# A change to a kernel

A Trainium2 kernel in raw Bass. Each change is traced through the code before it is run; then its result is given, and at the end why.

## The inputs

The reference program's inputs, by name, type and shape:

~~~text
x: float32 [4, 512, 512]
ctx_1024: float32 [4, 512, 256]
g_xattn: float32 [1]
g_ffn: float32 [1]
L0_xattn_in_proj_w: float32 [512, 256]
L0_xattn_conv_w: float32 [512, 4]
L0_xattn_conv_b: float32 [512]
L0_xattn_x_proj_w: float32 [48, 512]
L0_xattn_dt_proj_w: float32 [512, 16]
L0_xattn_dt_proj_b: float32 [512]
L0_xattn_A_log: float32 [512, 16]
L0_xattn_D: float32 [512]
L0_ffn_w_ln1: float32 [512]
L0_ffn_wq: float32 [512, 512]
L0_ffn_bq: float32 [512]
L0_ffn_wk: float32 [512, 512]
L0_ffn_bk: float32 [512]
L0_ffn_wv: float32 [512, 512]
L0_ffn_bv: float32 [512]
L0_ffn_wo: float32 [512, 512]
L0_ffn_w_ln2: float32 [512]
L0_ffn_w_router: float32 [512, 8]
L0_ffn_w_gate_e: float32 [8, 512, 352]
L0_ffn_w_up_e: float32 [8, 512, 352]
L0_ffn_w_down_e: float32 [8, 352, 512]
L0_ffn_w_sh_gate: float32 [512, 1408]
L0_ffn_w_sh_up: float32 [512, 1408]
L0_ffn_w_sh_down: float32 [1408, 512]
L0_ffn_w_sh_eg: float32 [512, 1]
~~~

## The kernel

This version passes the check below. Parts that the changes do not touch are left out, as marked.

~~~python
import numpy as np
from contextlib import ExitStack
import concourse.bass as bass
from concourse import mybir
B, L, H = 4, 512, 512
DC = 256
DI, NS, DR = 512, 16, 16
TAPS = 4
NH, HD = 16, 32
NE, EI = 8, 352
NU = 12
P = 128
T4 = L // P
KC = H // P
HB = 2
TH = HB * T4
CW = [128, 128, 96]
NCH = len(CW)
NG = HB
GW = KC * 2 * EI
DW = NCH * H
ROUTE = 10
MASKED = -3.0e38
def build(nc, x_in, ctx_in, gates_in, w_in_in, chan_in, xproj_in, dtproj_in, watt_in, bqk_in,
# ... lines 25 to 29 left out
    ds = bass.ds
    SCALE = float(HD) ** -0.5
    ctx = ExitStack()
    with ctx:
        def sem(name):
            return ctx.enter_context(nc.semaphore(name))
# ... lines 36 to 40 left out
        xs = keep("xs", [P, B * T4, H])
        ident = keep("ident", [P, P])
# ... lines 43 to 45 left out
        chan = keep("chan", [P, T4, TAPS + 3 + NS])
        aneg = keep("aneg", [P, T4, NS])
        gates = keep("gates", [P, 2])
        tg = keep("tg", [P, 4])
        tgq = keep("tgq", [P, 1])
        mhalf, eps5, eps6, mone, perh = [keep(n, [P, T4]) for n in ("mhalf", "eps5", "eps6", "mone", "perh")]
        tick = keep("tick", [P, 1])
        wln = keep("wln", [P, 2, KC])
        cmb = keep("cmb", [P, B * T4, NU])
# ... lines 55 to 57 left out
        wah = mid("wah", [P, KC, 4 * H], f32r)
        wal = mid("wal", [P, KC, 4 * H], f32r)
# ... lines 60 to 95 left out
        h1h = att("h1h", [P, KC, L], f32r)
        h1l = att("h1l", [P, KC, L], f32r)
        QK = att("QK", [P, 2 * T4, L])
        V = att("V", [P, T4, H])
# ... lines 100 to 105 stand in the diff
        ri = att("ri", [P, T4, NH])
        cn = att("cn", [P, H])
        cth = att("cth", [P, KC, P], f32r)
        ctl = att("ctl", [P, KC, P], f32r)
# ... lines 110 to 126 left out
        exa = arena(s3)
        wgr = exa("wgr", [P, GW])
        wdr = exa("wdr", [P, DW])
        wgh = exa("wgh", [P, KC, 2 * EI], f32r)
        wgl = exa("wgl", [P, KC, 2 * EI], f32r)
        wdh = exa("wdh", [P, NCH, H], f32r)
        wdl = exa("wdl", [P, NCH, H], f32r)
        fah = exa("fah", [P, NCH, HB * L], f32r)
        fal = exa("fal", [P, NCH, HB * L], f32r)
# ... lines 136 to 141 stand in the diff
        A45 = pb("A45", [P, 2, L])
        A67 = pb("A67", [P, 2, L])
        bank = [t[:, k, :] for t in (A01, A23, A45, A67) for k in range(2)]
        Q = bank[0:4]
        DA = bank[4:6]
        HT = bank[6:8]
        SB = [A01, A23]
# ... lines 149 to 154 stand in the diff
        consts = sem("consts")
        scanw_in = [sem(f"scan_weights_loaded{h}") for h in range(2)]
        ddiag_s = sem("ddiag_made")
        rows_made = sem("rows_of_constants_made")
        z_bn, z_mv, z_norm, z_n, z_t, z_done = [sem("z_" + n) for n in
                                                ("stats", "meanvar", "norm", "normed", "tanh", "done")]
        xp_mm, cv_init, cv_tap, u_t, u_done = [sem(n) for n in
                                               ("inproj_ready", "conv_started", "conv_tap", "u_tanh", "u_done")]
        xd_mm, xd_ready, b_stored = sem("xdbl_product"), sem("xdbl_ready"), sem("b_stored")
        bb_in = [sem("b_rows_loaded0"), sem("b_rows_loaded1")]
        ct_mm, ct_ready = sem("c_transposed"), sem("c_ready")
        dt_mm, dt_abs, dt_rel, dt_e, dt_l, dl_done, du_done = [sem("delta_" + n) for n in
                                                               ("product", "abs", "relu", "exp", "log", "done", "times_u")]
        yi_mm, yi_done, zT_ready = sem("du_term_product"), sem("y_started"), sem("z_transposed")
        dA_ready, gb_ready, scan_done = sem("decay_ready"), sem("input_ready"), sem("scan_done")
        hT_ready, y_acc, y_z, x1_done = sem("states_transposed"), sem("y_added"), sem("y_gated"), sem("x1_done")
        wraw_in, wah_done, wal_done = sem("att_weights_loaded"), sem("att_weights_hi"), sem("att_weights_lo")
# ... lines 172 to 187 left out
        gt, gt_e, gt_t, att_done = sem("gating_step"), sem("gating_exp"), sem("gating_tanh"), sem("attention_done")
        wg_in, wd_in = sem("gate_up_loaded"), sem("down_loaded")
        wgh_s, wgl_s, wdh_s, wdl_s = sem("gate_up_hi"), sem("gate_up_lo"), sem("down_hi"), sem("down_lo")
# ... lines 191 to 196 stand in the diff
        C_SC = 8
        C_HT = 8
        C_YA = 4
        C_GB = 4
        C_WL = 1
        C_DA = 8
        C2 = 2
        C1 = 1
# ... lines 205 to 216 stand in the diff
            e.wait_ge(h2l_kept, T4 * HB * (half + 1))
        def experts_ended(e, half):
            e.wait_ge(d_acc, NU * TH * (half + 1) + C_DA)
        @block.sync
        def _(sp):
# ... lines 222 to 227 left out
            def scan_stage(half):
                if half:
                    experts_ended(sp, half - 1)
                sp.dma_start(cT[:], ctx_in[half]).then_inc(ctx_in_s[half], 16)
                for dst, src in ((w_in[:], w_in_in), (xproj[:], xproj_in), (dtproj[:], dtproj_in)):
                    sp.dma_start(dst, src).then_inc(scanw_in[half], 16)
                if half == 0:
                    load_consts()
                    for h in range(2):
                        sp.dma_start(xs[:, h * TH:(h + 1) * TH, :], x_in[h]).then_inc(x_in_s[h], 16)
                with sp.Fori(HB * half, HB * half + HB) as g:
                    for c in range(KC // HB):
                        sp.wait_ge(wal_done, (KC // HB) * g + c + C_WL)
                        sp.dma_start(wraw[:], watt_in[:, (g - HB * half) * (KC // HB) + c, :]
                                     ).then_inc(wraw_in, 16)
                    sp.wait_ge(xd_ready, g + 1)
                    sp.dma_start(b_scratch[g], xd[DR:DR + NS, :]).then_inc(b_stored, 16)
                    with sp.Fori(0, NS // NL) as i:
                        sp.wait_ge(b_stored, 16 * g + 16 + C_BST)
                        for s in range(2):
                            sp.wait_ge(gb_ready, NS * g + NL * i + 2 * s - 2 + C_GB)
                            sp.dma_start(BB[:, s], b_scratch[g, ds(NL * i + 2 * s, 2), :]
                                         .partition_broadcast(P)).then_inc(bb_in[s], 16)
            def attention_stage(half):
                scan_ended(sp, half)
# ... lines 253 to 270 stand in the diff
        @block.tensor
        def _(pe):
            pe.sem_inc(hT_ready, C_HT)
# ... lines 274 to 284 left out
            def scan_stage(half):
# ... lines 286 to 290 left out
                with pe.Fori(HB * half, HB * half + HB) as g:
# ... lines 292 to 328 left out
                    with pe.Fori(0, NS // NL) as i:
                        for n in range(NL):
                            step = NS * g + NL * i + n
                            pe.wait_ge(scan_done, T4 * step + T4 + C_SC)
                            for tt in range(T4):
                                pe.wait_ge(y_acc, T4 * step + tt - 1 + C_YA)
                                for et in range(T4):
                                    mm = nc.tensor.transpose(HT[tt % 2][:, et * P:(et + 1) * P],
                                                             HS[:, n % 2, et, tt * P:(tt + 1) * P], ident[:])
                                mm.then_inc(hT_ready, 1)
            def attention_stage(half):
                scan_ended(pe, half)
# ... lines 341 to 346 stand in the diff
                    pe.wait_ge(a_hp, T4 * g + T4)
                    for k in range(KC):
                        for tt in range(T4):
                            mm = nc.tensor.transpose(bank[k][:, tt * P:(tt + 1) * P],
# ... lines 351 to 374 left out
                    def scores(u):
                        i, hpair = divmod(u, NH // 2)
                        W = P * (i + 1)
# ... lines 378 to 449 left out
                            finish(u // 8 - 1, (1, 2, 4, 6).index(u % 8))
                    weigh(31)
                    for step in range(4):
# ... lines 453 to 471 stand in the diff
                            pe.wait_ge(f_al, NG * NCH * k + NCH * (tt // T4 + 1) + C2)
                        pe.wait_ge(d_acc, TH * k + tt - 1 + C_DA)
                        split_product(FD[tt % 2],
# ... lines 475 to 482 stand in the diff
        def _(act):
            for s in (qb_ready, ex_done, f_ah):
                act.sem_inc(s, C2)
# ... lines 486 to 497 left out
            def scan_stage(half):
# ... lines 499 to 501 left out
                with act.Fori(HB * half, HB * half + HB) as g:
# ... lines 503 to 544 left out
                    with act.Fori(0, NS // NL) as i:
                        for n in range(NL):
                            step = NS * g + NL * i + n
                            for et in range(T4):
                                act.wait_ge(scan_done, T4 * step + et - 1 + C_SC)
                                nc.scalar.activation(DA[et % 2], DL[:, et, :], ACT.Exp,
                                                     scale=aneg[:, et, ds(NL * i + n, 1)]).then_inc(dA_ready, 1)
            def attention_stage(half):
# ... lines 553 to 558 stand in the diff
                    act.wait_ge(att_done, g + C1)
                    for tt in range(T4):
                        nc.scalar.activation(XL[:, tt, :], xs[:, ds(T4 * g + tt, 1), :], ACT.Identity,
                                             bias=ast[:, 2, tt:tt + 1], scale=ast[:, 1, tt:tt + 1]
# ... lines 563 to 577 left out
                    def probs(u):
                        i, hpair = divmod(u, NH // 2)
                        W = P * (i + 1)
# ... lines 581 to 588 left out
                    def copy_even(u):
                        W = P * (u // (NH // 2) + 1)
# ... lines 591 to 618 left out
                    for step in range(3):
                        finish(3, step)
                    act.wait_ge(gt, GT * g + 2)
                    nc.scalar.activation(pr[:, 1], pr[:, 0], ACT.Exp).then_inc(gt_e, 1)
# ... lines 623 to 656 stand in the diff
        def _(dve):
            dve.sem_inc(x1_done, C_X1)
            dve.sem_inc(scan_done, C_SC)
            dve.sem_inc(y_acc, C_YA)
# ... lines 661 to 666 stand in the diff
                for t in range(T4):
                    nc.vector.bn_stats(six[:, t, :], rows[:, ds(T4 * g + t, 1), :]).then_inc(s_six, 1)
                dve.wait_ge(s_six, (T4 + 1) * g + T4)
                nc.vector.memset(tick[:], 0.0).then_inc(s_six, 1)
                for t in range(T4):
                    nc.vector.bn_aggr(two[:, t, :], six[:, t, :]).then_inc(s_two, 1)
            def scan_stage(half):
# ... lines 674 to 681 left out
                with dve.Fori(HB * half, HB * half + HB) as g:
# ... lines 683 to 729 left out
                    for tt in range(T4):
                        dve.wait_ge(y_z, T4 * g + tt + 1)
                        nc.vector.scalar_tensor_tensor(xs[:, ds(T4 * g + tt, 1), :], YA[:, tt, :], tg[:, 2:3],
                                                       xs[:, ds(T4 * g + tt, 1), :], ALU.mult, ALU.add
                                                       ).then_inc(x1_done, 1)
            def attention_stage(half):
                scan_ended(dve, half)
# ... lines 737 to 742 stand in the diff
                    for k in range(KC):
                        dve.wait_ge(h1_hi, KC * g + k + 1)
                        nc.vector.scalar_tensor_tensor(h1l[:, k, :], bank[k], wln[:, 0, k:k + 1],
# ... lines 746 to 759 left out
                    def row_max(u):
                        W = P * (u // (NH // 2) + 1)
# ... lines 762 to 767 left out
                    def copy_odd(u):
                        W = P * (u // (NH // 2) + 1)
# ... lines 770 to 842 left out
                    step_(nc.vector.tensor_scalar(cmb[:, ds(T4 * g, T4), 0:NE], cc[:, 0], tg[:, 3:4], None, ALU.mult))
                    nc.vector.tensor_copy(cmb[:, ds(T4 * g, T4), NE:NU],
                                          gs[:, 0, :].unsqueeze(2).broadcast_to([P, T4, NU - NE])
# ... lines 846 to 854 stand in the diff
                        nc.vector.scalar_tensor_tensor(fp[rows, s % 2, :], ft[rows, s % 2, :], 1.0,
                                                       FG[s % 2][rows, :], ALU.add, ALU.mult).then_inc(f_p, 1)
                        dve.wait_ge(f_p, S0 + s + 1 + C2)
                        dve.wait_ge(f_ah, S0 + s - 1 + C2)
# ... lines 859 to 878 stand in the diff
            pool.sem_inc(wgl_s, C1)
            pool.sem_inc(wdl_s, C1)
            for row, value in ((mhalf, -0.5), (eps5, 1e-5), (eps6, 1e-6), (mone, -1.0), (perh, 1.0 / H)):
                nc.gpsimd.memset(row[:], value).then_inc(rows_made, 1)
            pool.wait_ge(rows_made, 5)
            def scan_stage(half):
                if half:
                    experts_ended(pool, half - 1)
                with pool.Fori(HB * half, HB * half + HB) as g:
                    pool.wait_ge(z_mv, T4 * g + T4)
                    nc.gpsimd.tensor_tensor(zst[:, 0, :], mv[:, :, 1], eps5[:], ALU.add).then_inc(z_norm, 1)
                    pool.wait_ge(z_norm, 4 * g + 1)
                    nc.gpsimd.tensor_tensor(zst[:, 1, :], zst[:, 0, :], mhalf[:], ALU.pow).then_inc(z_norm, 1)
                    pool.wait_ge(z_norm, 4 * g + 2)
                    nc.gpsimd.tensor_tensor(zst[:, 2, :], mv[:, :, 0], zst[:, 1, :], ALU.mult).then_inc(z_norm, 1)
                    pool.wait_ge(z_norm, 4 * g + 3)
                    nc.gpsimd.tensor_tensor(zst[:, 3, :], zst[:, 2, :], mone[:], ALU.mult).then_inc(z_norm, 1)
                    for c in range(KC // HB):
                        q = (KC // HB) * g + c
                        pool.wait_ge(wah_done, q + 1)
                        k = (g - HB * half) * (KC // HB) + c
                        nc.gpsimd.tensor_tensor(wal[:, ds(k, 1), :], wraw[:].unsqueeze(1),
                                                wah[:, ds(k, 1), :].bitcast(f32),
                                                ALU.subtract).then_inc(wal_done, 1)
                    with pool.Fori(0, NS // NL) as i:
                        pool.wait_ge(du_done, g + 1)
                        pool.wait_ge(yi_done, T4 * g + T4)
                        for n in range(NL):
                            step = NS * g + NL * i + n
                            if n % 2 == 0:
                                pool.wait_ge(bb_in[n // 2], 16 * ((NS // NL) * g + i + 1))
                            pool.wait_ge(scan_done, T4 * step - T4 + C_SC)
                            nc.gpsimd.tensor_tensor(GB[:, n % 2], DU[:],
                                                    BB[:, n // 2, n % 2, :].unsqueeze(1).broadcast_to([P, T4, L]),
                                                    ALU.mult).then_inc(gb_ready, 1)
            def attention_stage(half):
                scan_ended(pool, half)
                pool.wait_ge(attc_in[half], 80)
                with pool.Fori(HB * half, HB * half + HB) as g:
# ... lines 918 to 935 left out
                    for i in range(T4):
# ... lines 937 to 947 left out
                        nc.gpsimd.tensor_tensor(h2l[:, :, ds((g - HB * half) * L + i * P, P)], hw[:],
                                                cth[:].bitcast(f32), ALU.subtract).then_inc(h2l_kept, 1)
                        nc.gpsimd.tensor_tensor(ctl[:], hw[:], cth[:].bitcast(f32), ALU.subtract
# ... lines 951 to 973 stand in the diff
    a = {k: np.asarray(v) for k, v in inputs.items()}
    f = np.float32
    def rows(w, k):
# ... lines 977 to 979 left out
    chan = np.concatenate([a["L0_xattn_conv_w"], a["L0_xattn_conv_b"][:, None], a["L0_xattn_dt_proj_b"][:, None],
                           a["L0_xattn_D"][:, None], a["L0_xattn_A_log"]], axis=1)
# ... lines 982 to 1021 left out
    b_scratch = nc.dram_tensor("b_scratch", (B, NS, L), mybir.dt.float32).ap()
# ... lines 1023 to 1026 left out
~~~

## The check

Each version is built for the chip and then run in the instruction-level simulator with its race detector on. The run must end, and the outputs must be finite and agree with the reference within bounds. A version can fail by a data race, a semaphore race, a deadlock, NaN or inf, wrong values, a read of memory that it has not written, or a refusal by the build. The simulator fills memory that was never written with NaN and refuses most reads of bytes that still belong to an earlier tile.

## Change 1, to the kernel above

~~~diff
--- before.py
+++ after.py
@@ -100,6 +100,7 @@
         EX = att("EX", [P, 2, 2, L])
         PT = att("PT", [P, 2, 2, L])
         QB, RC, RS = EX[:, 0], EX[:, 1], PT[:, 0]
+        wagain = [t[:].rearrange("p a b l -> p (a b l)") for t in (EX, PT)]
         nm = att("nm", [P, 2, 2])
         nb = att("nb", [P, 2, 2])
         rs = att("rs", [P, T4, NH])
@@ -136,6 +137,23 @@
         ft = exa("ft", [P, 2, L])
         fp = exa("fp", [P, 2, L])
         fa = exa("fa", [P, 2, L])
+        ew_in = exa("ew_in", [P, DC // P, DI])
+        exproj = exa("exproj", [P, T4, DR + 2 * NS])
+        edtproj = exa("edtproj", [DR, DI])
+        eddiag = exa("eddiag", [P, T4, P])
+        ecT = exa("ecT", [P, HB, DC // P, L])
+        eDL = exa("eDL", [P, T4, L])
+        eDU = exa("eDU", [P, T4, L])
+        eZS = exa("eZS", [P, T4, L])
+        eYA = exa("eYA", [P, T4, L])
+        eHS = exa("eHS", [P, 2, L])
+        eGB = exa("eGB", [P, 2, L])
+        exd = exa("exd", [DR + 2 * NS, L])
+        eCt = exa("eCt", [P, T4, NS])
+        eBB = exa("eBB", [P, 2, L])
+        ebn = exa("ebn", [P, T4, 6])
+        emv = exa("emv", [P, T4, 2])
+        ezst = exa("ezst", [P, 4, T4])
         s3.close()
         A01 = pb("A01", [P, 2, L])
         A23 = pb("A23", [P, 2, L])
@@ -149,6 +167,11 @@
         PB = A45
         CX, WK = bank[6], bank[7]
         FG, FU, FD = bank[0:2], bank[2:4], bank[4:6]
+        EB = bank[6:8]
+        UQ = NU // HB
+        UP = 2
+        UN = UQ - UP
+        SU = 16
         const_in = sem("const_in")
         x_in_s = [sem(f"x_loaded{h}") for h in range(2)]
         ctx_in_s = [sem(f"ctx_loaded{h}") for h in range(2)]
@@ -191,6 +214,12 @@
         gu_mm, f_t, f_p, f_a, f_ah, f_al = [sem(n) for n in
                                             ("gate_up_product", "gate_tanh", "gate_done", "act_ready", "act_hi", "act_lo")]
         d_mm, d_acc, stored = sem("down_product"), sem("down_added"), sem("out_stored")
+        z_t4, z_d4, u_t4, u_d4 = [sem(n) for n in ("z_tanh_part", "z_done_part", "u_tanh_part", "u_done_part")]
+        gb4, y4 = sem("input_part_ready"), sem("y_part_added")
+        watt_in_s = [sem("att_weights_loaded_even"), sem("att_weights_loaded_odd")]
+        wah2, wal2 = sem("att_weights_hi_again"), sem("att_weights_lo_again")
+        C_G4 = 8
+        C4 = 4
         C_X1 = 4
         C_BST = 16
         C_ZT = 1
@@ -205,12 +234,34 @@
         NL = 4
         GT = 27
         block = ctx.enter_context(nc.Block())
+        def beside(unit, before, step, after):
+            def run(e, prepare=None):
+                for g in range(HB, B):
+                    k0 = UQ * (g - HB)
+                    for n in range(UP):
+                        unit(k0 + n, lambda j, *late, n=n: before(g, SU * n + j, *late))
+                    prepare and prepare(g)
+                    last = g == B - 1
+                    with e.Fori(0, UN - last) as i:
+                        unit(i + (k0 + UP), lambda j, *late: step(g, i, j, *late))
+                    if last:
+                        unit(k0 + UQ - 1, lambda j, *late: step(g, UN - 1, j, *late), more=False)
+                    after(g)
+            return run
+        def nth(g, i, j):
+            return T4 * NS * g + SU * i + j
+        def column(i, j):
+            n = i * (SU // T4) + j // T4
+            return slice(n, n + 1) if isinstance(n, int) else ds(n, 1)
         def wait_apart(e, what, value):
             e.wait_ge(const_in, 96)
             e.wait_ge(what, value)
         def scan_ended(e, half):
             e.wait_ge(x1_done, T4 * HB * (half + 1) + C_X1)
-            e.wait_ge(wal_done, KC * (half + 1) + C_WL)
+            if half:
+                experts_ended(e, half - 1)
+            else:
+                e.wait_ge(wal_done, KC + C_WL)
         def attention_ended(e, half):
             e.wait_ge(att_done, HB * (half + 1) + C1)
             e.wait_ge(h2h_kept, T4 * HB * (half + 1))
@@ -253,18 +304,45 @@
                 for dst, src in ((bqk[:], bqk_in), (bvb[:], bv_in.partition_broadcast(P)),
                                  (rope[:], rope_in), (perm[:], perm_in), (rtw[:], route_in)):
                     sp.dma_start(dst, src).then_inc(attc_in[half], 16)
+                if half:
+                    for c in range(KC):
+                        if c >= 2:
+                            sp.wait_ge(wal2, c - 1)
+                        sp.dma_start(wagain[c % 2], watt_in[:, c, :]).then_inc(watt_in_s[c % 2], 16)
             def expert_stage(half):
                 attention_ended(sp, half)
-                with sp.Fori(NU * half, NU * half + NU) as k:
-                    u = k - NU * half
-                    sp.wait_ge(wgl_s, k + C1)
-                    sp.dma_start(wgr[:], wffn_in[u, :, 0:GW]).then_inc(wg_in, 16)
-                    sp.wait_ge(wdl_s, k + C1)
-                    sp.dma_start(wdr[:], wffn_in[u, :, GW:GW + DW]).then_inc(wd_in, 16)
+                K0 = NU * half
+                def unit(k):
+                    sp.wait_ge(wgl_s, KC * k + C1)
+                    sp.dma_start(wgr[:], wffn_in[k - K0, :, 0:GW]).then_inc(wg_in, 16)
+                    sp.wait_ge(wdl_s, NCH * k + C1)
+                    sp.dma_start(wdr[:], wffn_in[k - K0, :, GW:GW + DW]).then_inc(wd_in, 16)
+                if half:
+                    with sp.Fori(K0, K0 + NU) as k:
+                        unit(k)
+                else:
+                    sp.dma_start(wgr[:], wffn_in[0, :, 0:GW]).then_inc(wg_in, 16)
+                    sp.dma_start(wdr[:], wffn_in[0, :, GW:GW + DW]).then_inc(wd_in, 16)
+                    sp.dma_start(ecT[:], ctx_in[1]).then_inc(ctx_in_s[1], 16)
+                    for dst, src in ((ew_in[:], w_in_in), (exproj[:], xproj_in), (edtproj[:], dtproj_in)):
+                        sp.dma_start(dst, src).then_inc(scanw_in[1], 16)
+                    for g in range(HB, B):
+                        for k in range(UQ * (g - HB), UQ * (g - HB) + UP):
+                            if k:
+                                unit(k)
+                        sp.wait_ge(xd_ready, g + 1)
+                        sp.dma_start(b_scratch[g], exd[DR:DR + NS, :]).then_inc(b_stored, 16)
+                        sp.wait_ge(b_stored, 16 * g + 16 + C_BST)
+                        with sp.Fori(0, UN) as i:
+                            unit(i + (UQ * (g - HB) + UP))
+                            for n in range(SU // T4):
+                                sp.wait_ge(gb4, T4 * NS * (g - HB) + SU * i + T4 * (n - 2) + T4 + C_G4)
+                                sp.dma_start(eBB[:, n % 2, :], b_scratch[g, ds(4 * i + n, 1), :]
+                                             .partition_broadcast(P)).then_inc(bb_in[n % 2], 16)
                 experts_ended(sp, half)
                 sp.dma_start(out[half], xs[:, half * TH:(half + 1) * TH, :]).then_inc(stored, 16)
+            scan_stage(0)
             for half in range(2):
-                scan_stage(half)
                 attention_stage(half)
                 expert_stage(half)
             sp.wait_ge(stored, 32)
@@ -341,6 +419,8 @@
                 pe.wait_ge(attc_in[half], 80)
                 pe.wait_ge(consts, 7)
                 pe.wait_ge(rt_split, 2 * (half + 1))
+                if half:
+                    pe.wait_ge(wal2, KC)
                 with pe.Fori(HB * half, HB * half + HB) as g:
                     U0 = 32 * g
                     pe.wait_ge(att_done, g + C1)
@@ -453,19 +533,21 @@
                         finish(3, step)
             def expert_stage(half):
                 attention_ended(pe, half)
-                with pe.Fori(NU * half, NU * half + NU) as k:
-                    pe.wait_ge(wgh_s, k + 1)
-                    pe.wait_ge(wgl_s, k + 1 + C1)
+                def unit(k, place=lambda j: None, more=True):
+                    pe.wait_ge(wgh_s, KC * k + KC)
+                    pe.wait_ge(wgl_s, KC * k + KC + C1)
                     for s in range(NG * NCH):
                         grp, c = divmod(s, NCH)
                         pe.wait_ge(f_a, NG * NCH * k + s - 1 + C2)
-                        for o, bk in ((0, FG), (EI, FU)):
+                        for j, o, bk in ((0, 0, FG), (1, EI, FU)):
                             mm = split_product(bk[s % 2][0:CW[c], :],
                                                [lambda j, w=w: w[:, j, o + c * P:o + c * P + CW[c]] for w in (wgh, wgl)],
                                                [lambda j, w=w: w[:, j, grp * L:(grp + 1) * L] for w in (h2h, h2l)], KC)
-                        mm.then_inc(gu_mm, 1)
-                    pe.wait_ge(wdh_s, k + 1)
-                    pe.wait_ge(wdl_s, k + 1 + C1)
+                            if j:
+                                mm.then_inc(gu_mm, 1)
+                            place(2 * s + j)
+                    pe.wait_ge(wdh_s, NCH * k + NCH)
+                    pe.wait_ge(wdl_s, NCH * k + NCH + C1)
                     for tt in range(TH):
                         if tt % T4 == 0:
                             pe.wait_ge(f_ah, NG * NCH * k + NCH * (tt // T4 + 1) + C2)
@@ -475,8 +557,82 @@
                                       [lambda c, w=w: w[0:CW[c], c, tt * P:(tt + 1) * P] for w in (fah, fal)],
                                       [lambda c, w=w: w[0:CW[c], c, :] for w in (wdh, wdl)], NCH
                                       ).then_inc(d_mm, 1)
+                        if tt % 2 == 0:
+                            place(2 * NG * NCH + tt // 2)
+                def before(g, j):
+                    if j in (0, 2, 4, 6):
+                        et = j // 2
+                        if et == 0:
+                            pe.wait_ge(x1_done, T4 * g + C_X1)
+                        if et >= 2:
+                            pe.wait_ge(cv_tap, 12 * g + 3 * (et - 2) + 3)
+                        for k in range(DC // P):
+                            mm = nc.tensor.matmul(EB[et % 2], ew_in[:, k, et * P:(et + 1) * P],
+                                                  ecT[:, g - HB, k, :], start=(k == 0), stop=(k == DC // P - 1))
+                        mm.then_inc(xp_mm, 1)
+                    if j == 12:
+                        pe.wait_ge(u_d4, T4 * (g - HB) + T4)
+                        for et in range(T4):
+                            mm = nc.tensor.matmul(EB[0][0:DR + 2 * NS, :], exproj[:, et, :], eDU[:, et, :],
+                                                  start=(et == 0), stop=(et == T4 - 1))
+                        mm.then_inc(xd_mm, 1)
+                    if j == 13:
+                        wait_apart(pe, xd_ready, g + 1)
+                        n3 = DR + 2 * NS
+                        for tt in range(T4):
+                            mm = nc.tensor.transpose(EB[1][:, tt * n3:(tt + 1) * n3],
+                                                     exd[:, tt * P:(tt + 1) * P], ident[0:n3, 0:n3])
+                        mm.then_inc(ct_mm, 1)
+                    if j in (15, 17, 19, 21):
+                        et = (j - 15) // 2
+                        if et == 1:
+                            pe.wait_ge(ct_ready, g + 1)
+                        if et >= 2:
+                            pe.wait_ge(dt_abs, T4 * g + et - 1)
+                            pe.wait_ge(dt_rel, T4 * g + et - 1)
+                        nc.tensor.matmul(EB[et % 2], edtproj[:, et * P:(et + 1) * P], exd[0:DR, :],
+                                         start=True, stop=True).then_inc(dt_mm, 1)
+                    if j in (26, 27, 28, 29):
+                        tt = j - 26
+                        if tt == 0:
+                            pe.wait_ge(dt_abs, T4 * g + T4)
+                            pe.wait_ge(dt_rel, T4 * g + T4)
+                        if tt >= 2:
+                            pe.wait_ge(yi_done, T4 * g + tt - 1)
+                        for et in range(T4):
+                            mm = nc.tensor.matmul(EB[tt % 2][:, et * P:(et + 1) * P],
+                                                  eDU[:, et, tt * P:(tt + 1) * P], eddiag[:, et, :],
+                                                  start=True, stop=True)
+                        mm.then_inc(yi_mm, 1)
+                def step(g, i, j):
+                    q = nth(g, i, j)
+                    pe.wait_ge(scan_done, q + 1 + C_SC)
+                    pe.wait_ge(y4, q - T4 * NS * HB + C4)
+                    for tt in range(T4):
+                        mm = nc.tensor.transpose(EB[1][:, tt * P:(tt + 1) * P],
+                                                 eHS[:, j % 2, tt * P:(tt + 1) * P], ident[:])
+                    mm.then_inc(hT_ready, 1)
+                def after(g):
+                    for tt in range(T4):
+                        if tt == 0:
+                            pe.wait_ge(scan_done, T4 * NS * (g + 1) + C_SC)
+                            pe.wait_ge(y4, T4 * NS * (g + 1 - HB) + C4)
+                        if tt >= 2:
+                            pe.wait_ge(y_z, T4 * g + tt - 1)
+                        for rt in range(T4):
+                            mm = nc.tensor.transpose(EB[tt % 2][:, rt * P:(rt + 1) * P],
+                                                     eZS[:, rt, tt * P:(tt + 1) * P], ident[:])
+                        mm.then_inc(zT_ready, 1)
+                if half:
+                    with pe.Fori(NU, 2 * NU) as k:
+                        unit(k)
+                else:
+                    pe.wait_ge(ctx_in_s[1], 16)
+                    pe.wait_ge(scanw_in[1], 48)
+                    pe.wait_ge(ddiag_s, 2 * T4)
+                    beside(unit, before, step, after)(pe)
+            scan_stage(0)
             for half in range(2):
-                scan_stage(half)
                 attention_stage(half)
                 expert_stage(half)
         @block.scalar
@@ -553,6 +709,10 @@
                 scan_ended(act, half)
                 act.wait_ge(attc_in[half], 80)
                 nc.scalar.activation(rth[:], rtw[:], ACT.Copy).then_inc(rt_split, 1)
+                if half:
+                    for c in range(KC):
+                        act.wait_ge(watt_in_s[c % 2], 16 * (c // 2 + 1))
+                        nc.scalar.activation(wah[:, c, :], wagain[c % 2], ACT.Copy).then_inc(wah2, 1)
                 with act.Fori(HB * half, HB * half + HB) as g:
                     U0 = 32 * g
                     act.wait_ge(a_norm, 8 * g + 8)
@@ -623,34 +783,107 @@
                     nc.scalar.activation(gs[:, 3, :], lg[:, :, NE], ACT.Tanh, scale=0.5).then_inc(gt_t, 1)
             def expert_stage(half):
                 attention_ended(act, half)
-                with act.Fori(NU * half, NU * half + NU) as k:
+                def split(k, c):
+                    if c == 0:
+                        act.wait_ge(wg_in, 16 * k + 16)
+                        act.wait_ge(gu_mm, NG * NCH * k + C1)
+                    nc.scalar.activation(wgh[:, c, :], wgr[:, c * 2 * EI:(c + 1) * 2 * EI], ACT.Copy
+                                         ).then_inc(wgh_s, 1)
+                def unit(k, place=lambda j: None, more=True):
                     S0 = NG * NCH * k
-                    act.wait_ge(wg_in, 16 * k + 16)
-                    act.wait_ge(gu_mm, S0 + C1)
-                    nc.scalar.activation(wgh[:], wgr[:].rearrange("p (k n) -> p k n", k=KC), ACT.Copy
-                                         ).then_inc(wgh_s, 1)
+                    def tanh(s):
+                        act.wait_ge(gu_mm, S0 + s + 1 + C1)
+                        act.wait_ge(f_p, S0 + s - 1 + C2)
+                        nc.scalar.activation(ft[0:CW[s % NCH], s % 2, :], FG[s % 2][0:CW[s % NCH], :], ACT.Tanh,
+                                             scale=0.5).then_inc(f_t, 1)
                     def round_act(s):
                         grp, c = divmod(s, NCH)
                         act.wait_ge(f_a, S0 + s + 1 + C2)
                         nc.scalar.activation(fah[0:CW[c], c, grp * L:(grp + 1) * L], fa[0:CW[c], s % 2, :],
                                              ACT.Copy).then_inc(f_ah, 1)
-                    for s in range(NG * NCH):
-                        c = s % NCH
-                        act.wait_ge(gu_mm, S0 + s + 1 + C1)
-                        act.wait_ge(f_p, S0 + s - 1 + C2)
-                        nc.scalar.activation(ft[0:CW[c], s % 2, :], FG[s % 2][0:CW[c], :], ACT.Tanh, scale=0.5
-                                             ).then_inc(f_t, 1)
+                    for s in range(NG * NCH + 1):
+                        place(2 * s)
+                        if s:
+                            tanh(s - 1)
+                        if s < NG * NCH:
+                            place(2 * s + 1)
                         if s:
                             round_act(s - 1)
-                        if s == 1:
-                            act.wait_ge(wd_in, 16 * k + 16)
-                            act.wait_ge(d_mm, TH * k + C1)
-                            nc.scalar.activation(wdh[:], wdr[:].rearrange("p (c n) -> p c n", c=NCH), ACT.Copy
+                        if 1 <= s <= NCH:
+                            c = s - 1
+                            if c == 0:
+                                act.wait_ge(wd_in, 16 * k + 16)
+                                act.wait_ge(d_mm, TH * k + C1)
+                            nc.scalar.activation(wdh[:, c, :], wdr[:, c * H:(c + 1) * H], ACT.Copy
                                                  ).then_inc(wdh_s, 1)
-                    round_act(NG * NCH - 1)
+                    for c in range(KC):
+                        if more:
+                            split(k + 1, c)
+                        if c < KC - 1:
+                            place(2 * NG * NCH + 1 + c)
+                def before(g, j):
+                    if j in (2, 4, 6, 8):
+                        et = j // 2 - 1
+                        act.wait_ge(xp_mm, T4 * g + et + 1)
+                        nc.scalar.activation(eDL[:, et, :], EB[et % 2], ACT.Identity,
+                                             bias=chan[:, et, TAPS:TAPS + 1],
+                                             scale=chan[:, et, TAPS - 1:TAPS]).then_inc(cv_init, 1)
+                    if j in (4, 6, 8, 10):
+                        et = j // 2 - 2
+                        act.wait_ge(cv_tap, 12 * g + 3 * et + 3)
+                        nc.scalar.activation(eYA[:, et, :], eDL[:, et, :], ACT.Tanh, scale=0.5).then_inc(u_t4, 1)
+                    if j in (7, 9):
+                        act.wait_ge(z_norm, 4 * g + 4)
+                        for rt in (j - 7, j - 6):
+                            nc.scalar.activation(eZS[:, rt, :], xs[:, T4 * g + rt, :], ACT.Identity,
+                                                 bias=ezst[:, 3, rt:rt + 1], scale=ezst[:, 1, rt:rt + 1]
+                                                 ).then_inc(z_n, 1)
+                    if j in (12, 14):
+                        act.wait_ge(z_n, T4 * g + T4)
+                        act.wait_ge(u_d4, T4 * (g - HB) + T4)
+                        nc.scalar.activation(eYA[:, j - 12:j - 10, :], eZS[:, j - 12:j - 10, :], ACT.Tanh,
+                                             scale=0.5).then_inc(z_t4, 1)
+                    if j == 13:
+                        act.wait_ge(xd_mm, g + 1)
+                        act.wait_ge(b_stored, 16 * g + C_BST)
+                        nc.scalar.activation(exd[:], EB[0][0:DR + 2 * NS, :], ACT.Copy, scale=0.5
+                                             ).then_inc(xd_ready, 1)
+                    if j == 15:
+                        act.wait_ge(ct_mm, g + 1)
+                        n3 = DR + 2 * NS
+                        nc.scalar.activation(eCt[:], EB[1][:, 0:T4 * n3].rearrange("p (t n) -> p t n", n=n3)
+                                             [:, :, DR + NS:n3], ACT.Copy).then_inc(ct_ready, 1)
+                    if j in (17, 19, 21, 23):
+                        et = (j - 17) // 2
+                        act.wait_ge(dt_mm, T4 * g + et + 1)
+                        act.wait_ge(z_d4, 2 * (g - HB) + 2)
+                        nc.scalar.activation(eYA[:, et, :], EB[et % 2], ACT.Abs,
+                                             bias=chan[:, et, TAPS + 1:TAPS + 2]).then_inc(dt_abs, 1)
+                    if j == 24:
+                        act.wait_ge(dt_abs, T4 * g + T4)
+                        nc.scalar.activation(eYA[:], eYA[:], ACT.Exp, scale=-1.0).then_inc(dt_e, 1)
+                    if j == 25:
+                        act.wait_ge(dt_e, g + 1)
+                        nc.scalar.activation(eYA[:], eYA[:], ACT.Ln, bias=1.0).then_inc(dt_l, 1)
+                def first(g):
+                    act.wait_ge(dl_done, g + 1)
+                    act.wait_ge(yi_done, T4 * g + T4)
+                def step(g, i, j):
+                    q = nth(g, i, j)
+                    act.wait_ge(scan_done, q + C_SC)
+                    nc.scalar.activation(EB[0], eDL[:, j % T4, :], ACT.Exp,
+                                         scale=aneg[:, j % T4, column(i, j)]).then_inc(dA_ready, 1)
+                for c in range(KC):
+                    split(NU * half, c)
+                if half:
+                    with act.Fori(NU, 2 * NU - 1) as k:
+                        unit(k)
+                    unit(2 * NU - 1, more=False)
+                else:
+                    beside(unit, before, step, lambda g: None)(act, first)
             make_consts()
+            scan_stage(0)
             for half in range(2):
-                scan_stage(half)
                 attention_stage(half)
                 expert_stage(half)
         @block.vector
@@ -661,6 +894,7 @@
             dve.sem_inc(d_acc, C_DA)
             for s in (rope_s, qk_done, f_p, f_a):
                 dve.sem_inc(s, C2)
+            dve.sem_inc(y4, C4)
             for s in (pt_b, cn_done, lg_done, att_done):
                 dve.sem_inc(s, C1)
             def stats(rows, six, two, s_six, s_two, g):
@@ -737,6 +971,11 @@
                 dve.wait_ge(attc_in[half], 80)
                 dve.wait_ge(rt_split, 2 * half + 1)
                 nc.vector.tensor_tensor(rtl[:], rtw[:], rth[:].bitcast(f32), ALU.subtract).then_inc(rt_split, 1)
+                if half:
+                    for c in range(KC):
+                        dve.wait_ge(wah2, c + 1)
+                        nc.vector.tensor_tensor(wal[:, c, :], wagain[c % 2], wah[:, c, :].bitcast(f32),
+                                                ALU.subtract).then_inc(wal2, 1)
                 with dve.Fori(HB * half, HB * half + HB) as g:
                     U0 = 32 * g
                     stats(xs, abn, amv, a_bn, a_mv, g)
@@ -846,9 +1085,9 @@
                                           ).then_inc(att_done, 1)
             def expert_stage(half):
                 attention_ended(dve, half)
-                with dve.Fori(NU * half, NU * half + NU) as k:
+                def unit(k, place=lambda j, late=False: None, more=True):
                     S0 = NG * NCH * k
-                    for s in range(NG * NCH):
+                    def act_of(s):
                         rows = slice(0, CW[s % NCH])
                         dve.wait_ge(f_t, S0 + s + 1)
                         dve.wait_ge(f_a, S0 + s - 1 + C2)
@@ -859,20 +1098,131 @@
                         dve.wait_ge(f_al, S0 + s - 1 + C2)
                         nc.vector.tensor_tensor(fa[rows, s % 2, :], FU[s % 2][rows, :], fp[rows, s % 2, :],
                                                 ALU.mult).then_inc(f_a, 1)
-                    for tt in range(TH):
+                    def add(tt):
                         dve.wait_ge(d_mm, TH * k + tt + 1 + C1)
                         dve.wait_ge(d_acc, TH * k + tt - TH + 1 + C_DA)
+                        w = k - NU * half
+                        w = slice(w, w + 1) if isinstance(w, int) else ds(w, 1)
                         nc.vector.scalar_tensor_tensor(xs[:, TH * half + tt, :], FD[tt % 2],
-                                                       cmb[:, TH * half + tt, ds(k - NU * half, 1)],
+                                                       cmb[:, TH * half + tt, w],
                                                        xs[:, TH * half + tt, :], ALU.mult, ALU.add
                                                        ).then_inc(d_acc, 1)
+                    for s in range(NG * NCH):
+                        place(2 * s)
+                        if s:
+                            act_of(s - 1)
+                            place(2 * s - 1, True)
+                        place(2 * s + 1)
+                        place(2 * s, True)
+                    D0 = 2 * NG * NCH
+                    place(D0)
+                    act_of(NG * NCH - 1)
+                    place(D0 - 1, True)
+                    add(0)
+                    place(D0, True)
+                    for n in range(1, T4):
+                        place(D0 + n)
+                        add(2 * n - 1)
+                        add(2 * n)
+                        place(D0 + n, True)
+                    add(TH - 1)
+                def before(g, j, late=False):
+                    if not late:
+                        return
+                    if j < 2:
+                        for t in (2 * j, 2 * j + 1):
+                            nc.vector.bn_stats(ebn[:, t, :], xs[:, T4 * g + t, :]).then_inc(z_bn, 1)
+                    if j == 3:
+                        dve.wait_ge(z_bn, (T4 + 1) * g + T4)
+                        nc.vector.memset(tick[:], 0.0).then_inc(z_bn, 1)
+                        for t in range(T4):
+                            nc.vector.bn_aggr(emv[:, t, :], ebn[:, t, :]).then_inc(z_mv, 1)
+                    if j in (2, 4, 6, 8):
+                        et = j // 2 - 1
+                        dve.wait_ge(cv_init, T4 * g + et + 1)
+                        for sh in range(1, TAPS):
+                            if sh > 1:
+                                dve.wait_ge(cv_tap, 12 * g + 3 * et + sh - 1)
+                            tap = TAPS - 1 - sh
+                            nc.vector.scalar_tensor_tensor(eDL[:, et, sh:L], EB[et % 2][:, 0:L - sh],
+                                                           chan[:, et, tap:tap + 1], eDL[:, et, sh:L],
+                                                           ALU.mult, ALU.add).then_inc(cv_tap, 1)
+                    if j in (5, 7, 9, 11):
+                        et = (j - 5) // 2
+                        dve.wait_ge(u_t4, T4 * (g - HB) + et + 1)
+                        nc.vector.scalar_tensor_tensor(eDU[:, et, :], eYA[:, et, :], 1.0, eDL[:, et, :],
+                                                       ALU.add, ALU.mult).then_inc(u_d4, 1)
+                    if j in (13, 15):
+                        dve.wait_ge(z_t4, 2 * (g - HB) + (j - 13) // 2 + 1)
+                        r = slice(j - 13, j - 11)
+                        nc.vector.scalar_tensor_tensor(eZS[:, r, :], eYA[:, r, :], 1.0, eZS[:, r, :],
+                                                       ALU.add, ALU.mult).then_inc(z_d4, 1)
+                    if j in (17, 19, 21, 23):
+                        et = (j - 17) // 2
+                        dve.wait_ge(dt_mm, T4 * g + et + 1)
+                        nc.vector.tensor_scalar(eDL[:, et, :], EB[et % 2], chan[:, et, TAPS + 1:TAPS + 2], 0.0,
+                                                ALU.add, ALU.max).then_inc(dt_rel, 1)
+                    if j == 26:
+                        dve.wait_ge(dt_l, g + 1)
+                        nc.vector.tensor_tensor(eDL[:], eDL[:], eYA[:], ALU.add).then_inc(dl_done, 1)
+                        dve.wait_ge(dl_done, g + 1)
+                    if j in (27, 28, 29, 30):
+                        tt = j - 27
+                        dve.wait_ge(yi_mm, T4 * g + tt + 1)
+                        nc.vector.tensor_copy(eYA[:, tt, :], EB[tt % 2]).then_inc(yi_done, 1)
+                    if j == 31:
+                        nc.vector.scalar_tensor_tensor(eDU[:], eDU[:], 0.5, eDL[:], ALU.mult, ALU.mult
+                                                       ).then_inc(du_done, 1)
+                def step(g, i, j, late=False):
+                    q = nth(g, i, j)
+                    r = q - T4 * NS * HB
+                    if not late:
+                        dve.wait_ge(gb4, r + 1 + C_G4)
+                        dve.wait_ge(dA_ready, q + 1)
+                        dve.wait_ge(hT_ready, q - 1 + C_HT)
+                        nc.vector.tensor_tensor_scan(eHS[:, j % 2, :], EB[0], eGB[:, j % 2, :],
+                                                     0.0, ALU.mult, ALU.add).then_inc(scan_done, 1)
+                    else:
+                        dve.wait_ge(hT_ready, q + 1 + C_HT)
+                        dve.wait_ge(y4, r - T4 + 1 + C4)
+                        et = j % T4
+                        for tt in range(T4):
+                            ins = nc.vector.scalar_tensor_tensor(eYA[:, tt, et * P:(et + 1) * P],
+                                                                 EB[1][:, tt * P:(tt + 1) * P],
+                                                                 eCt[:, tt, column(i, j)],
+                                                                 eYA[:, tt, et * P:(et + 1) * P],
+                                                                 ALU.mult, ALU.add)
+                        ins.then_inc(y4, 1)
+                def first(g):
+                    dve.wait_ge(yi_done, T4 * g + T4)
+                    dve.wait_ge(du_done, g + 1)
+                def after(g):
+                    dve.wait_ge(y4, T4 * NS * (g + 1 - HB) + C4)
+                    for tt in range(T4):
+                        dve.wait_ge(zT_ready, T4 * g + tt + 1 + C_ZT)
+                        nc.vector.tensor_tensor(eYA[:, tt, :], EB[tt % 2], eYA[:, tt, :], ALU.mult
+                                                ).then_inc(y_z, 1)
+                    for tt in range(T4):
+                        dve.wait_ge(y_z, T4 * g + tt + 1)
+                        nc.vector.scalar_tensor_tensor(xs[:, T4 * g + tt, :], eYA[:, tt, :], tg[:, 2:3],
+                                                       xs[:, T4 * g + tt, :], ALU.mult, ALU.add
+                                                       ).then_inc(x1_done, 1)
+                if half:
+                    with dve.Fori(NU, 2 * NU) as k:
+                        unit(k)
+                else:
+                    for et in range(T4):
+                        nc.vector.tensor_scalar(eddiag[:, et, :], ident[:], chan[:, et, TAPS + 2:TAPS + 3], 0.5,
+                                                ALU.mult, ALU.mult).then_inc(ddiag_s, 1)
+                    beside(unit, before, step, after)(dve, first)
+            scan_stage(0)
             for half in range(2):
-                scan_stage(half)
                 attention_stage(half)
                 expert_stage(half)
         @block.gpsimd
         def _(pool):
             pool.sem_inc(gb_ready, C_GB)
+            pool.sem_inc(gb4, C_G4)
             pool.sem_inc(wal_done, C_WL)
             pool.sem_inc(rope_c, C2)
             pool.sem_inc(f_al, C2)
@@ -951,23 +1301,65 @@
                                                 ).then_inc(h2l_done, 1)
             def expert_stage(half):
                 attention_ended(pool, half)
-                with pool.Fori(NU * half, NU * half + NU) as k:
+                def split(k, c):
+                    pool.wait_ge(wgh_s, KC * k + c + 1)
+                    nc.gpsimd.tensor_tensor(wgl[:, c, :], wgr[:, c * 2 * EI:(c + 1) * 2 * EI],
+                                            wgh[:, c, :].bitcast(f32), ALU.subtract).then_inc(wgl_s, 1)
+                def unit(k, place=lambda j: None, more=True):
                     S0 = NG * NCH * k
-                    pool.wait_ge(wgh_s, k + 1)
-                    nc.gpsimd.tensor_tensor(wgl[:], wgr[:].rearrange("p (k n) -> p k n", k=KC),
-                                            wgh[:].bitcast(f32), ALU.subtract).then_inc(wgl_s, 1)
-                    for s in range(NG * NCH):
+                    def rest(s):
                         grp, c = divmod(s, NCH)
                         pool.wait_ge(f_ah, S0 + s + 1 + C2)
                         cols = slice(grp * L, (grp + 1) * L)
                         nc.gpsimd.tensor_tensor(fal[0:CW[c], c, cols], fa[0:CW[c], s % 2, :],
                                                 fah[0:CW[c], c, cols].bitcast(f32), ALU.subtract).then_inc(f_al, 1)
-                        if s == 1:
-                            pool.wait_ge(wdh_s, k + 1)
-                            nc.gpsimd.tensor_tensor(wdl[:], wdr[:].rearrange("p (c n) -> p c n", c=NCH),
-                                                    wdh[:].bitcast(f32), ALU.subtract).then_inc(wdl_s, 1)
+                    for s in range(NG * NCH + 1):
+                        place(2 * s)
+                        if s < NG * NCH:
+                            place(2 * s + 1)
+                        if s:
+                            rest(s - 1)
+                        if 1 <= s <= NCH:
+                            c = s - 1
+                            pool.wait_ge(wdh_s, NCH * k + c + 1)
+                            nc.gpsimd.tensor_tensor(wdl[:, c, :], wdr[:, c * H:(c + 1) * H],
+                                                    wdh[:, c, :].bitcast(f32), ALU.subtract).then_inc(wdl_s, 1)
+                    for c in range(KC):
+                        if c < KC - 1:
+                            place(2 * NG * NCH + 1 + c)
+                        if more:
+                            split(k + 1, c)
+                def before(g, j):
+                    if j == 5:
+                        pool.wait_ge(z_mv, T4 * g + T4)
+                        nc.gpsimd.tensor_tensor(ezst[:, 0, :], emv[:, :, 1], eps5[:], ALU.add).then_inc(z_norm, 1)
+                        pool.wait_ge(z_norm, 4 * g + 1)
+                        nc.gpsimd.tensor_tensor(ezst[:, 1, :], ezst[:, 0, :], mhalf[:], ALU.pow).then_inc(z_norm, 1)
+                        pool.wait_ge(z_norm, 4 * g + 2)
+                        nc.gpsimd.tensor_tensor(ezst[:, 2, :], emv[:, :, 0], ezst[:, 1, :], ALU.mult
+                                                ).then_inc(z_norm, 1)
+                        pool.wait_ge(z_norm, 4 * g + 3)
+                        nc.gpsimd.tensor_tensor(ezst[:, 3, :], ezst[:, 2, :], mone[:], ALU.mult).then_inc(z_norm, 1)
+                def first(g):
+                    pool.wait_ge(du_done, g + 1)
+                def step(g, i, j):
+                    q = nth(g, i, j)
+                    if j % T4 == 0:
+                        n = j // T4
+                        pool.wait_ge(bb_in[n % 2], 16 * (HB * (NS // NL) + (NS // 2) * (g - HB) + n // 2 + 1) + 32 * i)
+                    pool.wait_ge(scan_done, q - 1 + C_SC)
+                    nc.gpsimd.tensor_tensor(eGB[:, j % 2, :], eDU[:, j % T4, :], eBB[:, (j // T4) % 2, :], ALU.mult
+                                            ).then_inc(gb4, 1)
+                for c in range(KC):
+                    split(NU * half, c)
+                if half:
+                    with pool.Fori(NU, 2 * NU - 1) as k:
+                        unit(k)
+                    unit(2 * NU - 1, more=False)
+                else:
+                    beside(unit, before, step, lambda g: None)(pool, first)
+            scan_stage(0)
             for half in range(2):
-                scan_stage(half)
                 attention_stage(half)
                 expert_stage(half)
 def host_layout(inputs):
~~~

### Trace

1. The hunks, in order.
- `wagain` gives EX and PT as flat [128, 2048] views.
- Seventeen `exa` tiles (`ew_in` to `ezst`) are added for a second copy of the scan's buffers.
- `EB = bank[6:8]`, `UQ`=6, `UP`=2, `UN`=4 and `SU`=16 are added.
- New semaphores: `z_t4`, `z_d4`, `u_t4`, `u_d4`, `gb4`, `y4`, `watt_in_s`, `wah2`, `wal2`, with `C_G4`=8 and `C4`=4.
- `beside`, `nth` and `column` are added; `scan_ended` waits for the experts when half is 1.
- SP reloads the attention weights in half 1, and in half 0 feeds weights, `ecT`, `exd` stores and `eBB` rows.
- PE, ACT, DVE and Pool get `unit` with `place` slots, `before` (32 slots over two units), `step` and `after`. Weight splits become per chunk, so `wgh_s`, `wgl_s` count by KC and `wdh_s`, `wdl_s` by NCH.
- `scan_stage(0)` is called once; half 1's scan runs beside half 0's experts.

2. Reloaded attention weights. SP: `if c >= 2: sp.wait_ge(wal2, c - 1)`, then a DMA to `wagain[c % 2]`. For c=2 the wait is 1, so DVE has finished with EX; for c=3 it is 2. ACT waits `16 * (c // 2 + 1)`: 16, 16, 32, 32 on two semaphores, one DMA in flight on each. DVE waits `wah2` c+1. Could later attention work write EX first? PE's `pe.wait_ge(wal2, KC)` holds the projections in half 1. The use of EX itself is in left-out lines; in the printed ones the reload is ordered.

3. Split counts. SP loads unit k after `wgl_s` ≥ 4k+1; with the initial 1 that is k whole units of four chunks. For k=1 it is 5, for k=11 it is 45. PE waits 4k+4 and 4k+5, and for the down weights 3k+3 and 3k+4. ACT's `split(k + 1, 0)` waits `gu_mm` 6(k+1)+1, which protects `wgh`. The counts agree.

4. Scan step counts in the beside loop. For g=2, i=0, j=0, q=128 and `scan_done` starts at 8+128=136. ACT waits 136, DVE's scan waits `gb4` ≥ 9, `dA_ready` ≥ 129 and `hT_ready` ≥ 135; PE waits 137 and `y4` ≥ 4. All are reachable. For `eBB`, block n waits for block n-2 to be consumed: n=2 waits 8+4=12. `bb_in[0]` stands at 128 after half 0, and the Pool waits 16·(8+0+0+1)=144. These hold.

5. Slot coverage in one unit. PE uses slots 0 to 11 inside the s loop and 12 to 15 after tt=0, 2, 4, 6. ACT uses `place(2 * s)` for s=0..6 (0, 2, ..., 12), `place(2 * s + 1)` for s=0..5, then 13, 14, 15 in the split loop. DVE has each slot twice, early and late. Every slot is visited, but where each slot stands relative to the expert work differs by engine; that decides the waits in `before`.

6. `before` for g=2 in unit 0, first slots. PE slot 0 issues xp product 0. ACT slot 2 (s=1, ahead of `tanh(0)`) waits `xp_mm` 9: met. DVE late 2 follows `act_of(0)`, which needs `tanh(0)`: met. ACT slot 4 (s=2, ahead of `tanh(1)`) waits `cv_tap` 27 from late 2: met, as late 2 needs only `tanh(0)`. ACT slot 10 (s=5, ahead of `tanh(4)`) waits the taps of et=3, issued by DVE in late 8. Late 8 is in DVE's s=4 pass, after `act_of(3)`, needing `tanh(3)`: met. A pattern shows: ACT at slot 2s has issued tanh only up to s-2.

7. ACT slot 12: could its wait depend on work behind it? It runs at s=6: `place(2 * s)` comes first, then `tanh(s - 1)`, that is `tanh(5)`. In slot 12 `before` does `act.wait_ge(u_d4, T4 * (g - HB) + T4)`, which for g=2 is 4. The increments of `u_d4` come only from DVE's `if j in (5, 7, 9, 11)`, one for each, and only in the late call, since `if not late: return` opens that function. The fourth is late 11.

8. Where DVE reaches late 11. In its s=5 pass the order is `place(10)`, `act_of(4)`, `place(9, True)`, `place(11)` (early, returns at once), `place(10, True)`. The loop ends there. Then come `place(D0)` with D0=12, `act_of(NG * NCH - 1)` which is `act_of(5)`, and only then `place(D0 - 1, True)`, late 11.

9. What `act_of(5)` waits for: `dve.wait_ge(f_t, S0 + s + 1)`, for unit 0 `f_t` ≥ 6. `f_t` is incremented by `tanh`, once per s, so the sixth is `tanh(5)`. On ACT that instruction stands behind slot 12.
 So ACT waits for `u_d4`=4, which stays at 3 until DVE passes `act_of(5)`; DVE waits for `f_t`=6, which stays at 5 until ACT passes slot 12. Each queue is in order: the Trainium skill's PSUM page states strict FIFO for the ScalarE and VectorE queues, and a wait holds what stands behind it.

10. Could an initial increment or other source open it? `u_d4` is a new name; the printed additions prime only `y4` and `gb4`, not `u_d4`. `f_t` has no C2 in its waits and the printed priming lists name `f_p` and `f_a`, not `f_t`. Unit 0 is the first unit, so no earlier count can be left over: `S0`=0 and `f_t` is incremented only in `tanh`. The cycle has no way out and does not depend on timing.

11. Remaining places, briefly. PE slot 12 also waits `u_d4` ≥ 4 and would stop too. ACT's Abs and DVE's add-max both read `EB[et % 2]` after `dt_mm` alone, with no order between them. The Trainium skill's PSUM page counts two readers of one bank and quadrant as a collision. That is in unit 1, slots 17 to 23, and is never reached. Whether the simulator flags two readers is not shown, and the first-half form is in left-out lines.
 The new tiles' total space cannot be formed from the printed lines.

12. Weighing. The certain fault is the cycle between ACT's slot 12 and DVE's late 11 in unit 0 of the first expert stage, met on every schedule. The two-reader access in unit 1 comes later and is only possible. The forecast is that the run stops with ACT waiting on `u_d4` and DVE on `f_t`: a deadlock.

Verdict before the run: it deadlocks (chance of passing: 4 in 100).

### Result

The version deadlocked.

~~~text
DeadlockException: Deadlock detected!
simulate(): machine quiescent with 53 timeline(s) still parked — deadlock:
  core 0 I-11639: parked on SemWait { wait: SyncWait { sync_type: semaphore, id: 208, ant_name: Some("act_hi"), wait_mode: sem_ge_imm, wait_value: Some(8), wait_reg: None }, receive_overhead_ns: 35 }
  core 0 I-157: parked on SemWait { wait: SyncWait { sync_type: semaphore, id: 122, ant_name: Some("xdbl_ready"), wait_mode: sem_ge_imm, wait_value: Some(3), wait_reg: None }, receive_overhead_ns: 0 }
  core 0 I-1939: parked on SemWait { wait: SyncWait { sync_type: semaphore, id: 216, ant_name: Some("u_done_part"), wait_mode: sem_ge_imm, wait_value: Some(4), wait_reg: None }, receive_overhead_ns: 29 }
[cut]
~~~

## Trying a fix

Steps 7 to 9 found it. `u_done_part` at 4 is ACT's slot 12 wait or PE's equal one; `xdbl_ready` at 3 is SP's and `act_hi` at 8 fits Pool's `rest(5)`. Slot 12 overwrites only `eYA` rows 0 and 1, so count 2 suffices; slot 14 needs 4.

~~~diff
--- before.py
+++ after.py
@@ -841,5 +841,5 @@
                     if j in (12, 14):
                         act.wait_ge(z_n, T4 * g + T4)
-                        act.wait_ge(u_d4, T4 * (g - HB) + T4)
+                        act.wait_ge(u_d4, T4 * (g - HB) + j - 10)
                         nc.scalar.activation(eYA[:, j - 12:j - 10, :], eZS[:, j - 12:j - 10, :], ACT.Tanh,
                                              scale=0.5).then_inc(z_t4, 1)
~~~

Slot 12 now waits for late 7, which follows `act_of(3)` and so only `tanh(3)`, already issued. Slot 14 waits for late 11, after `tanh(5)`. Each count covers exactly the rows overwritten. Recounting the later slots shows no other cycle. The risks are faults the stop hid: ACT and DVE both reading `EB` in slots 17 to 23, and `eDL` read in late 26 without a wait on `dt_rel`. Chance of passing: 66 in 100.

The patched version passed the check.

The pass confirms that two `u_d4` increments are enough for slot 12 and that the stop hid no fault the check reports; it was not run on a chip. The patch cures the fault and gives up no part of the change: the later tanh still waits for all four, and PE's slot 12 rightly keeps 4, since it reads every `eDU` row. The forecast's risk of "ACT and DVE both reading `EB`" is not one: `f_t` orders each pair. Nor is the `eDL` read: before late 26, `act_of(4)` waits on `f_p` for a DVE instruction issued after the last add-max.

## Why change 1 failed

The rule comes from the code's queue order and the PSUM page, which calls the ScalarE and VectorE queues strict FIFO: a wait must not need an increment that depends on work behind it on the same queue. Before the change, each half's `scan_stage` stood ahead of its `expert_stage`, so no scan wait needed a gate tanh queued behind it. A chip would hang too; that was not run.

The trace in hindsight. The trace's forecast was right, and for the real cause. Steps 7 to 9 decided it, and their counts agree with the code and with the parked wait.

Step 11 is false where it says the Abs and add-max run "after `dt_mm` alone, with no order between them". ACT issues the Abs of slot 17 before tanh(0) of unit 1, and DVE's late 17 follows `act_of(0)`, which waits for that tanh's `f_t`. Slots 19, 21 and 23 are ordered likewise through tanh(1), tanh(2) and tanh(3). The patched version keeps these lines and this order, so the suspected collision is not a second fault there.

Steps 2 and 11 left the attention's uses of EX and the space total to unprinted lines. The patched version's pass settles both for the simulator and the build.

To carry over. When two engines' work is interleaved by slot number, write out for each engine which main-loop instructions stand before each slot. Then check that every wait's last increment needs nothing queued behind that wait on the waiting engine.
